# Causal attention layer followed by a top-two routed mixture-of-experts layer

A Trainium2 kernel in Tile, and a series of changes to it. Each change is traced through the code, then its result is given.

The kernel runs causal attention over B = 8 sequences of T = 512 tokens in NU = 32 units of four heads: `front` finds row maxima, `back` computes shifted scores on TensorE and their exponentials on ScalarE, and `product` multiplies by the values. Each sequence then passes the output projection, a residual sum, layer-norm statistics and `route`; scatters put every token's two copies into the DRAM buffer XS, in one stretch of CAP rows per expert, and `fill` pads behind the tokens. The block loop loads up to 256 rows of one expert at a time, runs the two matrix products with Gelu, and scatters the scaled results by row id into OS. At the end the two copies of each token are gathered from OS, added to the residual and normalised. Dependencies and slots are tracked automatically, except for the XS and OS accesses put in no-dependency groups, for which `after_scatters` adds the waits by hand.

## The inputs

The reference program's inputs, by name, type and shape:

~~~text
L0_attn_x: float32 [8, 512, 128]
L0_attn_Wq: float32 [128, 128]
L0_attn_bq: float32 [128]
L0_attn_Wk: float32 [128, 128]
L0_attn_bk: float32 [128]
L0_attn_Wv: float32 [128, 128]
L0_attn_bv: float32 [128]
L0_attn_Wo: float32 [128, 128]
L0_attn_bo: float32 [128]
L0_ffn_gate_w: float32 [14, 128]
L0_ffn_w1: float32 [14, 128, 256]
L0_ffn_b1: float32 [14, 256]
L0_ffn_w2: float32 [14, 256, 128]
L0_ffn_b2: float32 [14, 128]
~~~

## The kernel

This version passes the check below. Parts that the changes do not touch are left out, as marked.

~~~python
from contextlib import ExitStack
import concourse.bass as bass
import concourse.tile as tile
from concourse import mybir
from concourse.masks import make_identity
from concourse._compat import with_exitstack
FP = mybir.dt.float32
AF = mybir.ActivationFunctionType
ALU = mybir.AluOpType
AX = mybir.AxisListType
BF = mybir.dt.bfloat16
I32 = mybir.dt.int32
P = 128
HEADS = 16
HD = 8
HS = 32
GH = P // HS
NG = HEADS // GH
PC = 3
KR = PC * PC * HD
KS = KR + PC
RING = 6
LAG = 12
LN_EPS = 1e-5
CLIP = 100.0
NEG = -1.0e30
LOWEST = -3.0e38
BIG = 1.0e6
ROUND = 12582912.0
SB = 2
@with_exitstack
def kernel_body(
# ... lines 33 to 37 left out
    wk: bass.AP,
    bk: bass.AP,
    wv: bass.AP,
    bv: bass.AP,
# ... lines 42 to 49 left out
):
    nc = tc.nc
    B, T, D = x.shape
    E, _, F = w1.shape
    NQ = T // P
    NT = B * NQ
    NFC = F // P
    SCALE = 1.0 / float(D) ** 0.5
    N = B * T
    CAP = N + SB * P
    PW = D + 2
    WW = F + NFC * D + NFC
    BT = SB * P
    EARLY = -(-(2 * (B - 2) * T - E * (BT - 1)) // BT)
    TILES = (2 * N - EARLY * BT + E * (P - 1)) // P
    PAIRS = (TILES - E) // 2
    SINGLES = TILES - 2 * PAIRS
    BLOCKS = [(0, n, SB) for n in range(EARLY)]
    BLOCKS += [(1, n, SB) for n in range(PAIRS - SINGLES)]
    for n in range(SINGLES):
        BLOCKS += [(1, PAIRS - SINGLES + n, SB), (2, n, 1)]
    NBLK = len(BLOCKS)
    NU = B * NG
    const = ctx.enter_context(tc.tile_pool(name="const", bufs=1))
    x_v = x.rearrange("b (t p) d -> p (b t) d", p=P)
    out_v = out.rearrange("b (t p) d -> p (b t) d", p=P)
    wnat = const.tile([P, 4, D], FP, tag="wnat", name="wnat")
    for i, w in enumerate((wq, wk, wv, wo)):
        nc.scalar.dma_start(wnat[:, i, :], w)
    x_sb = const.tile([P, NT, D], FP, tag="x_sb", name="x_sb")
    for b in range(B):
        nc.sync.dma_start(x_sb[:, b * NQ : (b + 1) * NQ, :], x_v[:, b * NQ : (b + 1) * NQ, :])
    ident = const.tile([P, P], FP, tag="ident", name="ident")
    make_identity(nc, ident)
    bias_q = const.tile([P, 1], FP, tag="bias_q", name="bias_q")
    bias_k = const.tile([P, 1], FP, tag="bias_k", name="bias_k")
    with nc.allow_non_contiguous_dma(reason="128 biases, one to a partition"):
        for src, dst in ((bq, bias_q), (bk, bias_k)):
            src_v = src.rearrange("(g j d) -> g d j", j=GH, d=HD)
            for g in range(NG):
                nc.scalar.dma_start(dst[g * P // NG : (g + 1) * P // NG], src_v[g])
    bv_bc = const.tile([P, D], FP, tag="bv_bc", name="bv_bc")
    bo_bc = const.tile([P, D], FP, tag="bo_bc", name="bo_bc")
    nc.scalar.dma_start(bv_bc, bv.partition_broadcast(P))
    nc.scalar.dma_start(bo_bc, bo.partition_broadcast(P))
    gate_nat = const.tile([E, D], FP, tag="gate_nat", name="gate_nat")
    nc.scalar.dma_start(gate_nat, gate_w)
    b1_nat = const.tile([E * NFC, P], FP, tag="b1_nat", name="b1_nat")
    nc.scalar.dma_start(b1_nat, b1.rearrange("e (c f) -> (e c) f", f=P))
    b2_blk = const.tile([P, NQ, D], FP, tag="b2_blk", name="b2_blk")
    nc.gpsimd.memset(b2_blk, 0.0)
    for t in range(NQ):
        nc.scalar.dma_start(b2_blk[HS * t : HS * t + E, t, :], b2)
    causal_bf = const.tile([P, 2, P], BF, tag="causal_bf", name="causal_bf")
    nc.gpsimd.memset(causal_bf, 0.0)
# ... lines 105 to 113 left out
    ident_bf = const.tile([P, P], BF, tag="ident_bf", name="ident_bf")
    make_identity(nc, ident_bf)
    rank = const.tile([P, E], FP, tag="rank", name="rank")
    for e in range(E):
        nc.gpsimd.memset(rank[:, e : e + 1], float(E - e))
    before_bf = const.tile([P, P], BF, tag="before_bf", name="before_bf")
# ... lines 120 to 129 left out
    ones_bf = const.tile([P, P], BF, tag="ones_bf", name="ones_bf")
    nc.gpsimd.memset(ones_bf, 1.0)
    ones = const.tile([P, P], FP, tag="ones", name="ones")
    nc.gpsimd.memset(ones, 1.0)
    power = const.tile([P, NQ], FP, tag="power", name="power")
    nc.gpsimd.memset(power, -0.5)
    def counting(name, shape, pattern, base, mult):
        raw = const.tile([P] + shape, I32, tag=f"{name}_i", name=f"{name}_i")
        nc.gpsimd.iota(raw, pattern=pattern, base=base, channel_multiplier=mult)
        dst = const.tile([P] + shape, FP, tag=name, name=name)
        nc.vector.tensor_copy(dst, raw)
        return dst
    row = counting("row", [1], [[0, 1]], 0, 1)
    base_e = counting("base_e", [E], [[CAP, E]], 0, 0)
    base_w = counting("base_w", [E], [[WW, E]], 0, 0)
    ids = counting("ids", [2, NT], [[N, 2], [P, NT]], 0, 1)
    place = const.tile([P, E], FP, tag="place", name="place")
    nc.vector.tensor_copy(place, base_e)
    wqT = const.tile([P, D], FP, tag="wqT", name="wqT")
    wkT = const.tile([P, D], FP, tag="wkT", name="wkT")
    DE = D + E
    wvX = const.tile([P, DE], FP, tag="wvX", name="wvX")
    woX = const.tile([P, DE], FP, tag="woX", name="woX")
    wvT, woT = wvX[:, 0:D], woX[:, 0:D]
    gate_sum = const.tile([P, E], FP, tag="gate_sum", name="gate_sum")
    gate_bias = const.tile([P, E], FP, tag="gate_bias", name="gate_bias")
    gateT = wvX[:, D:]
    b1T = const.tile([P, E * NFC], FP, tag="b1T", name="b1T")
    v_aug, qr, kr = [], [], []
    for i in range(2):
        va = const.tile([P, NQ, HEADS, HS], FP, tag=f"v_aug{i}", name=f"v_aug{i}")
        nc.gpsimd.memset(va, 0.0)
        nc.gpsimd.memset(va[:, :, :, HD : HD + 1], 1.0)
        v_aug.append(va)
    minus = const.tile([PC, GH, T], BF, tag="minus", name="minus")
    nc.vector.memset(minus, -1.0)
    ring = const.tile([P, RING, 2, GH, T], BF, tag="ring", name="ring")
    for i in range(RING):
        at = (i - NU % RING) % RING
        qr.append(ring[0:KS, at, 0])
        kr.append(ring[0:KS, at, 1])
        nc.scalar.dma_start(kr[i][KR:KS], minus)
    WR = ring.rearrange("p i s j t -> p (i s j t)").bitcast(FP)
    y_sb = const.tile([P, NT, PW], FP, tag="y_sb", name="y_sb")
    nc.gpsimd.tensor_copy(y_sb[:, :, D + 1], ids[:, 0, :])
    stats = const.tile([P, NT, 2], FP, tag="stats", name="stats")
    w_all = const.tile([P, NT, HS], FP, tag="w_all", name="w_all")
    nc.gpsimd.memset(w_all, 0.0)
    def layernorm_stats(pool, src, t):
        st = pool.tile([P, nc.vector.BN_STATS_DIM], FP, tag="bn", name=f"bn_{t}", bufs=4)
        nc.vector.bn_stats(st, src)
        nc.vector.bn_aggr(stats[:, t, :], st)
    def layernorm_scale(pool, c, n):
        ts = slice(c * NQ, (c + 1) * NQ)
        rstd = pool.tile([P, NQ], FP, tag="rstd", name=f"rstd_{n}_{c}")
        shift = pool.tile([P, NQ], FP, tag="shift", name=f"shift_{n}_{c}")
        nc.gpsimd.tensor_scalar(rstd, stats[:, ts, 1], LN_EPS, 1.0, ALU.add, ALU.mult)
        nc.gpsimd.tensor_tensor(rstd, rstd, power, ALU.pow)
        nc.gpsimd.tensor_tensor(shift, stats[:, ts, 0], rstd, ALU.mult)
        nc.gpsimd.tensor_scalar(shift, shift, -1.0, 0.0, ALU.mult, ALU.add)
        return rstd, shift
    dram = ctx.enter_context(tc.tile_pool(name="dram", bufs=1, space=bass.MemoryType.DRAM))
    XS = dram.tile([E * CAP, PW], FP, tag="XS", name="XS")
    OS = dram.tile([2 * N, D], FP, tag="OS", name="OS")
    scatters = {}
    plan = ctx.enter_context(tc.tile_pool(name="plan", bufs=1))
    into = ctx.enter_context(tc.tile_pool(name="into", bufs=6))
    def scatter(key, dst, idx, src, bound):
        inst = nc.gpsimd.indirect_dma_start(
            dst,
            bass.IndirectOffsetOnAxis(ap=idx, axis=0),
            src,
# ... lines 202 to 206 left out
        tc.add_to_no_dep_group(key, inst.ins)
        scatters.setdefault(key, []).append(inst.ins)
        return inst
    def after_scatters(inst, those):
        for s in those:
            tc.add_manual_dep(
                inst.ins,
                s.name,
                mybir.DependencyInfo(mybir.DependencyClass.Sync, mybir.DependencyReason.DATA),
                reason="reads what they wrote",
            )
    UN = 5
    BSTEP = NG * UN
    with tc.tile_pool(name="work", bufs=2) as work, tc.tile_pool(
        name="scratch", bufs=2, space=bass.MemoryType.DRAM
    ) as scratch, tc.tile_pool(
        name="ps_m", bufs=2, space=bass.MemoryType.PSUM
    ) as ps_m, ExitStack() as inner, tc.manual_schedule():
        FIRST = 2
        first = inner.enter_context(tc.tile_pool(name="first", bufs=1))
        held = inner.enter_context(ExitStack())
        probs = held.enter_context(tc.tile_pool(name="probs", bufs=6))
        ps_u = held.enter_context(
            tc.tile_pool(name="ps_u", bufs=3, space=bass.MemoryType.PSUM)
        )
        def bank(name, dt=FP):
            return ps_m.tile([P, 2048 // mybir.dt.size(dt)], dt, tag="bank", name=name)
        def unit(name):
            return ps_u.tile([P, 2, T], FP, tag="unit", name=name)
        wt = bank("wt")
        for i in range(4):
            nc.tensor.transpose(wt[:, i * P : (i + 1) * P], wnat[:, i, :], ident)
        for i, dst in enumerate((wqT, wkT)):
            nc.vector.tensor_copy(
                dst.rearrange("p (g d j) -> p g d j", j=GH, d=HD),
                wt[:, i * P : (i + 1) * P].rearrange("p (g j d) -> p g d j", j=GH, d=HD),
            )
        for i, dst in ((2, wvT), (3, woT)):
            nc.vector.tensor_copy(dst, wt[:, i * P : (i + 1) * P])
        gt = bank("gt")
        nc.tensor.transpose(gt[:, 0:E], gate_nat, ident[:E, :E])
        nc.vector.tensor_copy(gateT, gt[:, 0:E])
        bo_t = bank("bo_t")
        nc.tensor.transpose(bo_t[:, 0:P], bv_bc, ident)
        bvT = work.tile([P, T], FP, tag="num", name="bvT")[:, 0:P]
# ... lines 252 to 255 left out
        boT = work.tile([P, T], FP, tag="num", name="boT")[:, 0:P]
        nc.vector.tensor_copy(boT, bo_t[:, 2 * P : 3 * P])
        gp = bank("gp")
        for i, w in enumerate((wnat[:, 3, :], boT, ones)):
            nc.tensor.matmul(gp[:, i * P : i * P + E], w, gateT, start=True, stop=True)
        for i, dst in enumerate((woX[:, D:], gate_bias, gate_sum)):
            nc.vector.tensor_copy(dst, gp[:, i * P : i * P + E])
        bt = bank("bt")
        nc.tensor.transpose(bt[:, 0 : E * NFC], b1_nat, ident[: E * NFC, : E * NFC])
        nc.vector.tensor_copy(b1T, bt[:, 0 : E * NFC])
        jobs = {}
        def at(step, fn, *args):
            jobs.setdefault(step, []).append((fn, args))
        xTs, attns, pieces = {}, {}, {}
        def load_xT(b):
            tp = bank(f"xt_{b}")
            for t in range(NQ):
                nc.tensor.transpose(tp[:, t * P : (t + 1) * P], x_sb[:, b * NQ + t, :], ident)
            xTs[b] = work.tile([P, T], FP, tag="xT", name=f"xT_{b}")
            nc.scalar.copy(xTs[b], tp)
        xgs, lgs = {}, {}
        def wide_bank(name):
            ps = bank(name)
            return ps[:, 0 : 2 * DE].rearrange("p (t w) -> p t w", w=DE)
        def values(b):
            xgs[b] = work.tile([P, NQ, E], FP, tag="xg", name=f"xg_{b}", bufs=4)
            for half in range(2):
# ... lines 283 to 292 left out
                nc.scalar.copy(
                    v_aug[b % 2][:, ts, :, 0:HD],
                    vp[:, :, 0:D].rearrange("p t (h d) -> p t h d", d=HD),
                )
                nc.scalar.copy(xgs[b][:, ts, :], vp[:, :, D:])
# ... lines 298 to 300 left out
        def split(step, b, w, bias, nm):
            ps = bank(f"{nm}_{b}")
            nc.tensor.matmul(ps, w, xTs[b], start=True, stop=True)
            pc = work.tile([P, PC, T], BF, tag=f"{nm}pc", name=f"{nm}pc_{b}", bufs=1)
            nc.scalar.activation(pc[:, 0, :], ps, AF.Identity, bias=bias)
            rest = work.tile([P, T], FP, tag=f"{nm}rest", name=f"{nm}rest_{b}", bufs=1)
# ... lines 307 to 309 left out
            sc = scratch.tile([NG * HD, PC, GH, T], BF, tag=f"{nm}sc", name=f"{nm}sc_{b}")
            pieces[nm, b] = sc
            def store(cs):
                for c in cs:
                    nc.sync.dma_start(sc[:, c].rearrange("d j t -> d j t"), pc[:, c, :])
            def others():
                nc.scalar.copy(pc[:, 1, :], rest)
                nc.vector.tensor_tensor(pc[:, 2, :], rest, pc[:, 1, :], ALU.subtract)
            if step < 0:
                others()
                store(range(PC))
            else:
                at(step + 1, others)
                at(step + 1, store, (0,))
                at(step + 2, store, (1, 2))
        def load_rows(u):
            b, g = divmod(u, NG)
            q, k = (
                pieces[nm, b][g * HD : (g + 1) * HD].rearrange("d c j t -> d c (j t)")
                for nm in ("q", "k")
            )
            nc.sync.dma_start(
                kr[u % RING][0:KR].rearrange("r j t -> r (j t)"),
                k.rearrange("d c w -> (d c) w")
                .unsqueeze(1)
                .to_broadcast([HD * PC, PC, GH * T]),
            )
            for a in range(PC):
                nc.sync.dma_start(
                    qr[u % RING][a : KR : PC].rearrange("r j t -> r (j t)"),
                    q[:, a : a + 1, :].to_broadcast([HD, PC, GH * T]),
                )
        marks = {}
        def scores(ps, col, u, j, qb, first):
            W = (qb + 1) * P
            nc.tensor.matmul(
                ps[:, col : col + W],
                qr[u % RING][0:KR, j, qb * P : (qb + 1) * P],
                kr[u % RING][0:KR, j, :W],
                start=first,
                stop=False,
                skip_group_check=True,
            )
        def mask(out, n):
            nc.tensor.matmul(
                out,
                ident_bf,
                causal_bf[:, 0:n, :],
                start=False,
                stop=True,
                skip_group_check=True,
            )
        def front(u, i):
            if i == 0:
                marks[u] = work.tile([P, GH, 8], FP, tag="mx", name=f"mx_{u}")
            mx = marks[u]
            ps = unit(f"f_{u}_{i}")
            for half in range(2):
                bk = ps[:, half, :]
                if i == 0:
                    for s in range(2):
                        scores(bk, s * 2 * P, u, 2 * half + s, 1, s == 0)
                    mask(bk.rearrange("p (s k) -> p s k", s=2)[:, :, P:], 2)
                elif i < 3:
                    j = 2 * (i - 1) + half
                    scores(bk, 0, u, j, 2, True)
                    scores(bk, 3 * P, u, j, 0, False)
                    mask(bk[:, 2 * P :].rearrange("p (s k) -> p s k", s=2), 2)
                else:
                    scores(bk, 0, u, 2 * (i - 3) + half, 3, True)
                    mask(bk[:, 3 * P :].unsqueeze(1), 1)
            if i == 0:
                nc.vector.reduce_max(
                    mx[:, :, 5], ps.rearrange("p b (s k) -> p (b s) k", s=2), axis=AX.X
                )
            elif i < 3:
# ... lines 386 to 390 left out
                )
            else:
                j = 2 * (i - 3)
                nc.vector.reduce_max(mx[:, j : j + 2, 7], ps, axis=AX.X)
            if i == 2:
                nc.vector.reduce_max(mx[:, :, 6], mx[:, :, 1:4], axis=AX.X)
        def shift_pieces(u):
            mx = marks.pop(u)[:, :, 4:8]
            mp = work.tile([P, PC, GH, NQ], BF, tag="mp", name=f"mp_{u}")
            rest = work.tile([P, GH, NQ], FP, tag="mrest", name=f"mrest_{u}")
            nc.gpsimd.tensor_copy(mp[:, 0], mx)
            nc.gpsimd.tensor_tensor(rest, mx, mp[:, 0], ALU.subtract)
            nc.gpsimd.tensor_copy(mp[:, 1], rest)
            nc.gpsimd.tensor_tensor(mp[:, 2], rest, mp[:, 1], ALU.subtract)
            marks[u] = mp
        def shift_rows(u):
            mp = marks.pop(u)
            n = PC * NQ * GH
            tp = bank(f"mt_{u}", BF)
            nc.tensor.transpose(tp[:n, :P], mp.rearrange("p c j q -> p (c j q)"), ident_bf)
            mt = work.tile([n, P], BF, tag="mt", name=f"mt_{u}")
            nc.scalar.copy(mt, tp[:n, :P])
            nc.sync.dma_start(
                qr[u % RING][KR:KS].rearrange("c j (q t) -> c (j q) t", t=P),
                mt,
            )
        avs, pts, outs, sums = {}, {}, {}, {}
        QUICK = B - 2
        TURNED = 2
        PLAN = (16, 17, 18, 18, 19, 20, 21)
        def shifted(ps, col, u, j, kb, first):
            W = T - kb * P
            nc.tensor.matmul(
                ps[:, col : col + W],
                kr[u % RING][:, j, kb * P : (kb + 1) * P],
                qr[u % RING][:, j, kb * P :],
                start=first,
                stop=True,
                skip_group_check=True,
            )
        def select(pt, view, n):
            nc.gpsimd.affine_select(
                out=view,
                in_=view,
                pattern=[[0, k] for k in n] + [[1, P]],
                compare_op=ALU.is_ge,
                fill=0.0,
                base=0,
                channel_multiplier=-1,
            )
        def back(u, i):
            on_pe = u >= NU - TURNED
            def hide(out):
                if on_pe:
                    nc.tensor.matmul(
                        out,
                        causal_bf[:, 0, :],
                        ident_bf,
                        start=False,
                        stop=True,
                        skip_group_check=True,
                    )
            ps = unit(f"b_{u}_{i}")
            for half in range(2):
                bk = ps[:, half, :]
                if i < 2:
                    shifted(bk, 0, u, 2 * i + half, 0, True)
                    hide(bk[:, 0:P])
                elif i < 4:
                    j = 2 * (i - 2) + half
                    shifted(bk, 0, u, j, 1, True)
                    shifted(bk, 3 * P, u, j, 3, False)
                    hide(bk[:, 0:P])
                    hide(bk[:, 3 * P :])
                else:
                    for s in range(2):
                        shifted(bk, s * 2 * P, u, 2 * half + s, 2, s == 0)
                    for s in range(2):
                        hide(bk[:, s * 2 * P : (s * 2 + 1) * P])
            pt = probs.tile([P, 2, T], FP, tag="pt", name=f"pt_{u}_{i}")
            nc.scalar.activation(pt, ps, AF.Exp, scale=SCALE)
            if on_pe:
                pass
            elif i < 2:
                select(pt, pt[:, :, 0:P], (2,))
            elif i < 4:
                for c in (0, 3):
                    select(pt, pt[:, :, c * P : (c + 1) * P], (2,))
            else:
                select(pt, pt.rearrange("p b (s k) -> p (b s) k", s=2)[:, :, 0:P], (4,))
            pts[u, i] = pt
        def product(u, kb):
# ... lines 483 to 485 left out
            W = T - kb * P
            for j in range(GH):
                if kb == 2:
                    p = pts[u, 4][:, j // 2, j % 2 * 2 * P :][:, :W]
                else:
                    first = 0 if kb == 0 else 2
                    p = pts[u, first + j // 2][:, j % 2, (3 * P if kb == 3 else 0) :][:, :W]
                nc.tensor.matmul(
                    avs[u][HS * j : HS * (j + 1), kb * P :],
                    v_aug[b % 2][:, kb, g * GH + j, :],
                    p,
                    start=(kb == 0),
                    stop=(kb == 2),
                )
        def evacuate(u):
            outs[u] = work.tile([P, T], FP, tag="oT", name=f"oT_{u}", bufs=3)
            nc.scalar.copy(outs[u], avs.pop(u))
            b, g = divmod(u, NG)
            if b < QUICK:
                if g == 0:
                    sums[b] = scratch.tile([NG, P, T], FP, tag="osc", name=f"osc_{b}")
                nc.sync.dma_start(sums[b][g], outs.pop(u))
        RW = HEADS * T // P
        def divisors(b):
            sc = sums[b].rearrange("g (j s) t -> (g j) s t", s=HS)
            den = work.tile([P, RW], FP, tag="den", name=f"den_{b}")
            for i in range(P // RW):
                rows = slice(i * HEADS // 2, (i + 1) * HEADS // 2)
                nc.sync.dma_start(
                    den[i * RW : (i + 1) * RW, :],
                    sc[rows, HD, :].rearrange("h (c t) -> h c t", t=RW),
                )
            num = work.tile([P, T], FP, tag="num", name=f"num_{b}")
            nc.sync.dma_start(num, sc[:, 0:HD, :])
            outs["n", b] = num, den
        def invert(b):
            num, den = outs["n", b]
            nc.vector.reciprocal(den, den)
            rd = scratch.tile([HEADS, T], FP, tag="rd", name=f"rd_{b}")
            nc.sync.dma_start(rd.rearrange("h (c t) -> (h c) t", t=RW), den)
            rec = work.tile([P, T], FP, tag="recT", name=f"recT_{b}", bufs=1)
            nc.sync.dma_start(rec, rd.unsqueeze(1).to_broadcast([HEADS, HD, T]))
            outs["n", b] = num, rec
        def multiply(b):
            num, rec = outs.pop(("n", b))
            eng = nc.gpsimd if b < B - 3 else nc.vector
            eng.tensor_tensor(num, num, rec, ALU.mult)
            outs["a", b] = num, outs.pop(("x", b))
        def divide(u):
            b, g = divmod(u, NG)
            oT = outs.pop(u)
            tr = bank(f"tr_{u}")
            for qb in range(NQ):
                nc.tensor.transpose(
                    tr[:, qb * P : (qb + 1) * P], oT[:, qb * P : (qb + 1) * P], ident
                )
            tr_v = tr.rearrange("p (q j s) -> p q j s", j=GH, s=HS)
            rec = work.tile([P, NQ, GH, 1], FP, tag="rec", name=f"rec_{u}")
            nc.vector.reciprocal(rec, tr_v[:, :, :, HD : HD + 1])
            if g == 0:
                attns[b] = work.tile(
                    [P, NQ, NG, GH, HD], FP, tag="attn", name=f"attn_{b}", bufs=1
                )
            nc.vector.tensor_tensor(
                attns[b][:, :, g],
                tr_v[:, :, :, 0:HD],
                rec.to_broadcast([P, NQ, GH, HD]),
                ALU.mult,
            )
        def project(b):
            attn = attns.pop(b)
            tp = bank(f"at_{b}")
            for qb in range(NQ):
                nc.tensor.transpose(
                    tp[:, qb * P : (qb + 1) * P],
                    attn[:, qb].rearrange("p g j d -> p (g j d)"),
                    ident,
                )
            aT = work.tile([P, T], FP, tag="aT", name=f"aT_{b}", bufs=1)
            nc.scalar.copy(aT, tp)
            outs["a", b] = aT, outs.pop(("x", b))
        def add_bias(b):
            xb = work.tile([P, NQ, D], FP, tag="xb", name=f"xb_{b}")
            nc.gpsimd.tensor_tensor(
                xb,
                x_sb[:, b * NQ : (b + 1) * NQ, :],
                bo_bc.unsqueeze(1).to_broadcast([P, NQ, D]),
                ALU.add,
            )
            outs["x", b] = xb
        def residual(b):
            aT, xb = outs.pop(("a", b))
            lgs[b] = work.tile([P, NQ, E], FP, tag="lg", name=f"lg_{b}")
            xg = xgs.pop(b)
            for half in range(2):
                op = wide_bank(f"op_{b}_{half}")
                ts = slice(2 * half, 2 * half + 2)
                for t in range(2):
                    nc.tensor.matmul(
                        op[:, t, :],
                        aT[:, (2 * half + t) * P : (2 * half + t + 1) * P],
                        woX,
                        start=True,
                        stop=True,
                    )
                nc.vector.tensor_tensor(
                    y_sb[:, b * NQ + 2 * half : b * NQ + 2 * half + 2, 0:D],
                    op[:, :, 0:D],
                    xb[:, ts, :],
                    ALU.add,
                )
                nc.vector.tensor_tensor(lgs[b][:, ts, :], op[:, :, D:], xg[:, ts, :], ALU.add)
        def statistics(b, blocks):
            for qb in blocks:
                layernorm_stats(work, y_sb[:, b * NQ + qb, 0:D], b * NQ + qb)
        def load_weights(e):
            at_e = WR[:, e * WW : (e + 1) * WW]
            nc.sync.dma_start(at_e[:, 0:F], w1[e])
            nc.sync.dma_start(
                at_e[:, F : F + NFC * D].rearrange("p (c d) -> p c d", c=NFC),
                w2[e].rearrange("(c p) d -> p c d", p=P),
            )
            nc.vector.tensor_copy(at_e[:, F + NFC * D :], b1T[:, e * NFC : (e + 1) * NFC])
        def route(b):
            ts = slice(b * NQ, (b + 1) * NQ)
            def rt(name, shape, dt=FP):
                return work.tile([P] + shape, dt, tag=name, name=f"{name}_{b}")
            def over_e(a):
                return a.to_broadcast([P, NQ, E])
# ... lines 615 to 626 left out
            def normalise(blocks):
                for i in blocks:
                    t = b * NQ + i
                    nc.scalar.activation(
                        y_sb[:, t, 0:D],
                        y_sb[:, t, 0:D],
                        AF.Identity,
                        bias=shift[:, i : i + 1],
                        scale=rstd[:, i : i + 1],
                    )
# ... lines 637 to 653 left out
            second = work.tile([P, NQ, PW], FP, tag="second", name=f"second_{b}")
# ... lines 655 to 713 left out
        def fill_place():
            place_i = plan.tile([P, E], I32, tag="place_i", name="place_i")
            nc.vector.tensor_copy(place_i, place)
            return place_i
        def fill(place_i, e):
            eng = (nc.sync, nc.scalar)[e % 2]
            to = eng.value_load(
                place_i[0:1, e : e + 1], min_val=e * CAP, max_val=e * CAP + N
            )
            inst = eng.dma_start(
                XS[bass.ds(to, BT), :].rearrange("(p s) w -> p s w", s=SB),
                y_sb[:, 0:SB, :],
            )
            tc.declare_no_dep(inst.ins, group="XS", reason="no two of them write the same row")
            tc.add_to_no_dep_group("XS", inst.ins)
            scatters.setdefault("XS", []).append(inst.ins)
        def planning(n, base, count, blocks, tiles, limit=None):
            size = float(tiles * P)
            def pl(name, shape=(E,), dt=FP, bufs=1):
                return plan.tile([P, *shape], dt, tag=name, name=f"{name}_{n}", bufs=bufs)
# ... lines 734 to 800 left out
        bases = [
            plan.tile([P, E], FP, tag=f"base_{n}", name=f"base_{n}") for n in range(2)
        ]
        def in_blocks(name, count, size, shift):
            n = plan.tile([P, E], FP, tag=name, name=name)
            nc.vector.tensor_scalar(
                n, count, 1.0 / size, shift + 0.25 / size, ALU.mult, ALU.add
            )
            nc.vector.tensor_scalar(n, n, ROUND, -ROUND, ALU.add, ALU.add)
            return n
        def tokens(n, base):
            count = plan.tile([P, E], FP, tag=f"count_{n}", name=f"count_{n}")
            nc.vector.tensor_tensor(count, place, base, ALU.subtract)
            return count
        def plan_early():
            full = in_blocks("full", tokens(0, base_e), BT, -0.5)
            yield from planning(0, base_e, None, full, SB, EARLY)
        def plan_late():
            for n, tiles, limit in ((1, SB, PAIRS), (2, 1, None)):
                count = tokens(n, bases[n - 1])
                left = in_blocks(f"left_{n}", count, P, (P - 1.0) / P - 0.5)
                if n == 1:
                    left = in_blocks("pairs", left, SB, -0.5)
                yield from planning(n, bases[n - 1], count, left, tiles, limit)
                yield
        def step_of(u, i):
            return u * UN + i
        def proceed(step, steps, pace):
            for _ in range(pace):
                if next(steps, steps) is steps:
                    return
            at(step + 1, proceed, step + 1, steps, pace)
        for e in range(E):
            place_of = ((e + 1) * WW - 1) // (GH * T)
            at(step_of(NU - RING + place_of, UN) + LAG + 3, load_weights, e)
        for b in range(B):
            s0 = (b - 1) * BSTEP
            at(max(s0, -1), load_xT, b)
            for n, (w, bias, nm) in enumerate(((wqT, bias_q, "q"), (wkT, bias_k, "k"))):
                step = max(s0 + 5 + n, -1)
                at(step, split, step, b, w, bias, nm)
# ... lines 842 to 845 left out
        for u in range(NU):
# ... lines 847 to 859 left out
            if b < QUICK:
# ... lines 861 to 863 left out
                at(k + 15, multiply, b)
                r = k + (17 if b == QUICK - 1 else 22)
            elif b < B - 1:
                at(k + 3, add_bias, b)
                at(k + 8, project, b)
                r = k + 9
            else:
                at(k, add_bias, b)
                break
            at(r, residual, b)
            if b == QUICK - 1:
                at(r, statistics, b, range(NQ))
                at(r + 2, proceed, r + 2, route(b), 1)
            elif b < QUICK:
                at(r + 1, statistics, b, (0, 1))
                at(r + 2, statistics, b, (2, 3))
                at(r + 3, proceed, r + 3, route(b), 1)
            else:
                at(r + 1, statistics, b, range(NQ))
                at(r + 4, proceed, r + 4, route(b), 2)
            if b == B - 3:
# ... lines 885 to 889 left out
        def load(i):
            of, n, tiles = BLOCKS[i]
            at_row = nc.sync.value_load(
                wheres[of][0:1, 0, n : n + 1], min_val=0, max_val=E * CAP - tiles * P
            )
            xb = into.tile([P, SB, PW], FP, tag="xb", name=f"bxb_{i}")[:, 0:tiles, :]
            inst = nc.sync.dma_start(
                xb, XS[bass.ds(at_row, tiles * P), :].rearrange("(s p) w -> p s w", p=P)
            )
            if i == 0:
                early_rows = scatters["XS"][: 2 * NQ * (B - 2)]
                assert len(early_rows) == 2 * NQ * (B - 2)
                after_scatters(inst, early_rows)
            if i < EARLY:
                tc.declare_no_dep(
                    inst.ins,
                    group="XS",
                    keep=early_rows if i == 0 else (),
                    reason="rows of the first sequences, and behind the first load",
                )
                tc.add_to_no_dep_group("XS", inst.ins)
            elif i == EARLY:
                after_scatters(inst, scatters["XS"])
            blocks[i] = [xb]
        def weights(i):
            of, n, _ = BLOCKS[i]
            at_w = nc.scalar.value_load(
                wheres[of][0:1, 1, n : n + 1], min_val=0, max_val=(E - 1) * WW
            )
            pool = first if i % (2 * FIRST) < FIRST else ffn
            wt = pool.tile([P, WW], FP, tag="wt", name=f"wt_{i}", bufs=FIRST)
            nc.scalar.copy(wt, WR[:, bass.ds(at_w, WW)])
            blocks[i].insert(1, wt)
        def turn(i):
            of, n, tiles = BLOCKS[i]
            xb = blocks[i][0]
            if i < FIRST:
                tp = bank(f"x_{i}")[:, 0 : tiles * P]
            else:
                tp = ps_x.tile([P, BT], FP, tag="x", name=f"x_{i}")[:, 0 : tiles * P]
            for s in range(tiles):
                nc.tensor.transpose(tp[:, s * P : (s + 1) * P], xb[:, s, 0:D], ident)
            pool, k = (first, FIRST) if i < FIRST else (ffn, 3)
            xT = pool.tile([P, BT], FP, tag="xT", name=f"bxT_{i}", bufs=k)[:, 0 : tiles * P]
            nc.vector.tensor_copy(xT, tp)
            to = xb[:, :, D + 1]
            if of:
                to = ffn.tile([P, SB], FP, tag="to", name=f"bto_{i}")[:, 0:tiles]
                nc.vector.tensor_tensor(to, xb[:, :, D + 1], beyonds[of][:, :, n], ALU.max)
            to_i = first.tile([P, SB], I32, tag="to_i", name=f"bto_i_{i}", bufs=NBLK)[:, 0:tiles]
            nc.vector.tensor_copy(to_i, to)
            blocks[i] += [xT, to_i]
        def expert_in(i):
            xb, wt, xT, to_i = blocks[i]
            hp = ps_h.tile([P, NFC, BT], FP, tag="h", name=f"h_{i}")[:, :, 0 : xT.shape[1]]
            hT = ffn.tile([P, NFC, BT], FP, tag="hT", name=f"hT_{i}")[:, :, 0 : xT.shape[1]]
            for f in range(NFC):
                nc.tensor.matmul(
                    hp[:, f, :], wt[:, f * P : (f + 1) * P], xT, start=True, stop=True
                )
            for f in range(NFC):
                c = F + NFC * D + f
                nc.scalar.activation(
                    hT[:, f, :], hp[:, f, :], AF.Gelu, bias=wt[:, c : c + 1]
                )
            blocks[i].append(hT)
        def expert_out(i):
            xb, wt, xT, to_i, hT = blocks.pop(i)
            op = ps_o.tile([P, SB, D], FP, tag="o", name=f"o_{i}")
            ob = ffn.tile([P, SB, D], FP, tag="ob", name=f"ob_{i}", bufs=8)
            tiles = BLOCKS[i][2]
            for s in range(tiles):
                for f in range(NFC):
                    nc.tensor.matmul(
                        op[:, s, :],
                        hT[:, f, s * P : (s + 1) * P],
                        wt[:, F + f * D : F + (f + 1) * D],
                        start=(f == 0),
                        stop=(f == NFC - 1),
                    )
            for s in range(tiles):
                nc.vector.tensor_scalar(
                    ob[:, s, :], op[:, s, :], xb[:, s, D : D + 1], 0.0, ALU.mult, ALU.add
                )
                scatter("OS", OS[:, :], to_i[:, s : s + 1], ob[:, s, :], 2 * N - 1)
        def begin(i):
            weights(i)
            turn(i)
        AHEAD = 4
        START = 3
        for i in range(AHEAD):
            at(r_early, load, i)
        for i in range(FIRST):
            at(r_early + START + i, begin, i)
        s = -2
# ... lines 985 to 993 left out
        ffn = held.enter_context(tc.tile_pool(name="ffn", bufs=3, reuse_waits="tile"))
        ps_x, ps_h, ps_o = (
            held.enter_context(
                tc.tile_pool(
                    name=n, bufs=2, space=bass.MemoryType.PSUM, reuse_waits="tile"
                )
            )
# ... lines 1001 to 1003 left out
        def biases(c):
            ts = slice(c * NQ, (c + 1) * NQ)
            wp = bank(f"wp_{c}")
            nc.tensor.transpose(
                wp[:, 0:P],
                w_all[:, ts, :].rearrange("p t s -> p (t s)"),
                ident,
            )
            wT = ffn.tile([P, P], FP, tag="wT", name=f"wT_{c}")
            nc.vector.tensor_copy(wT, wp[:, 0:P])
            bp = bank(f"bp_{c}")
            nc.tensor.matmul(
                bp, wT, b2_blk.rearrange("p t d -> p (t d)"), start=True, stop=True
            )
            nc.vector.tensor_tensor(
                acc[:, ts, :],
                bp.rearrange("p (t d) -> p t d", d=D),
                y_sb[:, ts, 0:D],
                ALU.add,
            )
        u, b = NU - 1, B - 1
        last_route = route(b)
        def go_on(n):
            for _ in range(n):
                next(last_route, None)
        def fills(es):
            for e in es:
                fill(place_i, e)
        expert_in(0)
        divide(u)
        expert_in(1)
        expert_out(0)
        project(b)
        for i in range(NBLK):
            if i + AHEAD < NBLK:
                load(i + AHEAD)
            if 1 <= i < 4:
                go_on(1)
            if i == 4:
                place_i = fill_place()
                late = plan_late()
                fills(range(0, 4))
                go_on(4)
            if i == 5:
                fills(range(4, 8))
                go_on(4)
            if i + 2 < NBLK:
                begin(i + 2)
            if 1 <= i < 4:
                go_on(1)
            for _ in range(2 if i == 4 else i in (5, 6, 8, 9, 10, 11)):
                next(late)
            if 0 < i < NBLK - 1:
                expert_in(i + 1)
            if 1 <= i < 4:
                go_on(1)
            if i == 6:
                fills(range(8, E))
            if 4 <= i < 12:
                next(late, None)
            if i > 0:
                expert_out(i)
            else:
                residual(b)
                statistics(b, range(NQ))
            if i >= 12 and i % 4 == 0 and (i - 12) // 4 < B:
                biases((i - 12) // 4)
        for steps in (last_route, late):
            assert next(steps, steps) is steps
        out_k = OS.rearrange("(k t p) d -> k p t d", k=2, p=P)
        got, sums, scales = {}, {}, {}
        def gather(c):
            got[c] = []
            for k, eng in enumerate((nc.sync, nc.scalar)):
                o = ffn.tile([P, NQ, D], FP, tag=f"o{k}", name=f"o{k}_{c}", bufs=6)
                inst = eng.dma_start(o, out_k[k][:, c * NQ : (c + 1) * NQ, :])
                if c == 0:
                    after_scatters(inst, scatters["OS"])
                got[c].append(o)
        def add_up(c):
            sums[c] = bank(f"sum_{c}").rearrange("p (t d) -> p t d", d=D)
            parts = acc[:, c * NQ : (c + 1) * NQ, :], *got.pop(c)
            for i, part in enumerate(parts):
                nc.tensor.matmul(sums[c], ident, part, start=(i == 0), stop=(i == 2))
        def residual_2(c):
            ts = slice(c * NQ, (c + 1) * NQ)
            z = z_sb[:, ts, :]
            nc.vector.tensor_scalar(z, sums.pop(c), CLIP, -CLIP, ALU.min, ALU.max)
            nc.vector.tensor_tensor(z, z, y_sb[:, ts, 0:D], ALU.add)
            for i in range(NQ):
                layernorm_stats(ffn, z_sb[:, c * NQ + i, :], c * NQ + i)
            scales[c] = layernorm_scale(ffn, c, 1)
        def store(c):
            rstd, shift = scales.pop(c)
# ... lines 1098 to 1109 left out
        ffn = inner.enter_context(tc.tile_pool(name="tail", bufs=3, reuse_waits="tile"))
# ... lines 1111 to 1120 left out
_INS = [
# ... lines 1122 to 1136 left out
_OUTS = [((8, 512, 128), "float32")]
def kernel(**inputs):
# ... lines 1139 to 1145 left out
    for name in _INS:
        a = _np.ascontiguousarray(inputs[name])
        arrays[f"in_{name}_dram"] = a
        args.append(nc.dram_tensor(f"in_{name}_dram", a.shape, _mybir.dt.from_np(a.dtype), kind="ExternalInput").ap())
    for i, (shape, dtype) in enumerate(_OUTS):
        dt = _mybir.dt.from_np(_np.dtype(dtype))
        args.append(nc.dram_tensor(f"out_{i}_dram", shape, dt, kind="ExternalOutput").ap())
# ... lines 1153 to 1158 left out
~~~

## The check

Each version is built for the chip and then run in the instruction-level simulator with its race detector on. The run must end, and the outputs must be finite and agree with the reference within bounds. A version can fail by a data race (a PSUM bank conflict among them), a semaphore race, a deadlock, NaN or inf, wrong values, a read of memory that it has not written, or a refusal by the build. The simulator fills memory that was never written with NaN and refuses most reads of bytes that still belong to an earlier tile. Tile gives a tile its slot at its first write; tiles of one tag take their slots in the order in which the code first writes them, while other ready work may be reordered; a deadlock over slots is found when the kernel is built.

## Change 1, to the kernel above

~~~diff
--- before.py
+++ after.py
@@ -929,14 +929,14 @@
                 tp = ps_x.tile([P, BT], FP, tag="x", name=f"x_{i}")[:, 0 : tiles * P]
             for s in range(tiles):
                 nc.tensor.transpose(tp[:, s * P : (s + 1) * P], xb[:, s, 0:D], ident)
-            pool, k = (first, FIRST) if i < FIRST else (ffn, 3)
-            xT = pool.tile([P, BT], FP, tag="xT", name=f"bxT_{i}", bufs=k)[:, 0 : tiles * P]
+            pool, n = (first, FIRST) if i < FIRST else (ffn, 3)
+            xT = pool.tile([P, BT], FP, tag="xT", name=f"bxT_{i}", bufs=n)[:, 0 : tiles * P]
             nc.vector.tensor_copy(xT, tp)
             to = xb[:, :, D + 1]
             if of:
                 to = ffn.tile([P, SB], FP, tag="to", name=f"bto_{i}")[:, 0:tiles]
                 nc.vector.tensor_tensor(to, xb[:, :, D + 1], beyonds[of][:, :, n], ALU.max)
-            to_i = first.tile([P, SB], I32, tag="to_i", name=f"bto_i_{i}", bufs=NBLK)[:, 0:tiles]
+            to_i = (first if i < FIRST else ffn).tile([P, SB], I32, tag="to_i", name=f"bto_i_{i}", bufs=NBLK if i>=FIRST else FIRST)[:, 0:tiles]
             nc.vector.tensor_copy(to_i, to)
             blocks[i] += [xT, to_i]
         def expert_in(i):
@@ -1031,41 +1031,37 @@
                 fill(place_i, e)
         expert_in(0)
         divide(u)
-        expert_in(1)
-        expert_out(0)
         project(b)
+        residual(b)
+        statistics(b, range(NQ))
         for i in range(NBLK):
             if i + AHEAD < NBLK:
                 load(i + AHEAD)
-            if 1 <= i < 4:
+            if i < 3:
                 go_on(1)
-            if i == 4:
+            if i == 3:
                 place_i = fill_place()
                 late = plan_late()
                 fills(range(0, 4))
                 go_on(4)
-            if i == 5:
+            if i == 4:
                 fills(range(4, 8))
                 go_on(4)
             if i + 2 < NBLK:
                 begin(i + 2)
-            if 1 <= i < 4:
+            if i < 3:
                 go_on(1)
-            for _ in range(2 if i == 4 else i in (5, 6, 8, 9, 10, 11)):
+            for _ in range(2 if i == 3 else i in (4, 5, 7, 8, 9, 10)):
                 next(late)
-            if 0 < i < NBLK - 1:
+            if i + 1 < NBLK:
                 expert_in(i + 1)
-            if 1 <= i < 4:
+            if i < 3:
                 go_on(1)
-            if i == 6:
+            if i == 5:
                 fills(range(8, E))
-            if 4 <= i < 12:
+            if 3 <= i < 11:
                 next(late, None)
-            if i > 0:
-                expert_out(i)
-            else:
-                residual(b)
-                statistics(b, range(NQ))
+            expert_out(i)
             if i >= 12 and i % 4 == 0 and (i - 12) // 4 < B:
                 biases((i - 12) // 4)
         for steps in (last_route, late):
~~~

The change renames a variable in turn, splits to_i between first and ffn, runs residual and statistics before the block loop, moves expert_in(1) and expert_out(0) into the loop, and takes the routing, filling and planning steps one iteration earlier. Two things are to be checked: whether beyonds[of][:, :, n] in turn selects the block's own column, and whether last_route and late take their steps in an order that meets their dependencies and exhausts both.

`turn` opens with `of, n, tiles = BLOCKS[i]`; `load` and `weights` index `wheres[of]` with that n. The new `pool, n = (first, FIRST) if i < FIRST else (ffn, 3)` sets n to 3 from i = 2 on, before `beyonds[of][:, :, n]` is read. Every block with nonzero `of` takes column 3, whichever block it is.

For these blocks only that `ALU.max` can lift a padding row's id past the bound 2 * N - 1 = 8191. `fill` copies the same `y_sb[:, 0:SB, :]` behind every expert, so padding carries ids 0 to 255. Masked for another block's padding, such ids can survive, and `expert_out` scatters them onto OS rows that the true tokens' blocks also write. `scatter` puts all these DMAs into the group "OS", without dependency waits between them. The Trainium skill, "DMA: Bandwidth & Descriptors", says nothing orders DMAs across engines except a completion semaphore.

The step counts hold: `last_route` gets 9 + 4 + 4 = 17 calls after `residual`, `late` 3 + 2 + 2 + 1 + 8 = 16, in both versions. Two scatters race on rows of OS.

Verdict: it fails with a data race.

Result: the version failed with a data race.

~~~text
RaceCondition: Single-core race (core 0)
WRITE(OS_183) without proper synchronization with prior op WRITE(OS_183) that updates DMASW2_49 to 176, but this WRITE only waited on DMASW2_49 >= 160. Both are SDMA packets (numbered per (queue, engine) ring, over the whole run, in the order their producers registered them): prior is packet #82 on SWDGE queue 0 (qPoolDynamic) engine 3; current is packet #87 on SWDGE queue 0 (qPoolDynamic) engine 13: different SDMA engines of one queue, and nothing but a waited semaphore orders packets across engines. Remedy: wait the earlier DMA's semaphore before issuing the later one, or keep every packet o [cut]
[cut]
~~~

## Change 2, to the kernel above

~~~diff
--- before.py
+++ after.py
@@ -175,6 +175,7 @@
     stats = const.tile([P, NT, 2], FP, tag="stats", name="stats")
     w_all = const.tile([P, NT, HS], FP, tag="w_all", name="w_all")
     nc.gpsimd.memset(w_all, 0.0)
+    nc.gpsimd.memset(b2_blk, 0.0)
     def layernorm_stats(pool, src, t):
         st = pool.tile([P, nc.vector.BN_STATS_DIM], FP, tag="bn", name=f"bn_{t}", bufs=4)
         nc.vector.bn_stats(st, src)
@@ -234,9 +235,8 @@
         def unit(name):
             return ps_u.tile([P, 2, T], FP, tag="unit", name=name)
         wt = bank("wt")
-        for i in range(4):
+        for i, dst in enumerate((wqT, wkT)):
             nc.tensor.transpose(wt[:, i * P : (i + 1) * P], wnat[:, i, :], ident)
-        for i, dst in enumerate((wqT, wkT)):
             nc.vector.tensor_copy(
                 dst.rearrange("p (g d j) -> p g d j", j=GH, d=HD),
                 wt[:, i * P : (i + 1) * P].rearrange("p (g j d) -> p g d j", j=GH, d=HD),
~~~

The change adds a memset of b2_blk after the one on w_all, and merges the wnat transposes into the loop that copies wqT and wkT. Two things are to be checked: whether b2_blk holds the rows of b2 when biases multiplies by it, and whether the columns of wt copied into wvT and woT have been written by a transpose.

`b2_blk` is zeroed once, and then four DMAs on `nc.scalar` place b2 at partitions 32t onward, one copy per t. The added `nc.gpsimd.memset(b2_blk, 0.0)` covers the whole tile and comes later in the code. Overlapping writes of a tile keep code order, so the memset lands after the DMAs and wipes them. `biases` would multiply `wT` by zeros and lose the b2 term. This is a real fault, but `biases` is first called at i = 12 of the block loop.

`wt` is a fresh PSUM bank of 2048 // 4 = 512 columns. The merged loop runs over `(wqT, wkT)`, so i is 0 and 1, and its transposes write columns 0 to 255 only. `wnat[:, 2, :]` and `wnat[:, 3, :]` are no longer transposed into it.

The next loop, `for i, dst in ((2, wvT), (3, woT))`, copies columns 256 to 383 and then 384 to 511. VectorE's copy for i = 2 reads PSUM that nothing has written, far ahead of any `biases` call. On a chip, leftover PSUM contents would become the value weights.

Verdict: it reads memory that it has not written, or goes out of bounds.

Result: the version read memory that it had not written, or went out of bounds.

~~~text
RuntimeError: Attempt to read data for psum tensor wt_210 (id: 1) accessed memory that's uninitialized
~~~

## Change 3, to the kernel above

~~~diff
--- before.py
+++ after.py
@@ -455,13 +455,10 @@
                 bk = ps[:, half, :]
                 if i < 2:
                     shifted(bk, 0, u, 2 * i + half, 0, True)
-                    hide(bk[:, 0:P])
                 elif i < 4:
                     j = 2 * (i - 2) + half
                     shifted(bk, 0, u, j, 1, True)
                     shifted(bk, 3 * P, u, j, 3, False)
-                    hide(bk[:, 0:P])
-                    hide(bk[:, 3 * P :])
                 else:
                     for s in range(2):
                         shifted(bk, s * 2 * P, u, 2 * half + s, 2, s == 0)
~~~

The change removes the hide calls from the i < 2 and i < 4 branches of back and keeps those of the last branch. Two things are to be checked: whether the second shifted call in a bank, with first False, lands on columns whose written-bits are clear, and whether every diagonal block of pt that product reads has its future positions zeroed for units with on_pe.

In the `i < 4` branch the first `shifted` call has start=True, begins at column 0 and is W = 512 - 128 = 384 wide. It clears the written-bits of the bank and sets those of columns 0 to 383. The second call, for kb = 3, covers columns 384 to 511, whose bits are clear, so it overwrites. The removed `hide` calls came after both, so this place holds.

`on_pe` is true for u >= NU - TURNED = 30, that is for units 30 and 31: sequence 7, g = 2 and 3, heads 8 to 15. For them the `select` calls are skipped by `if on_pe: pass`, so `hide` was the only causal mask on the scores in `back`. Now only the last branch, kb = 2, has one.

`product` reads the pt tiles of kb = 0, 1 and 3 with their diagonal blocks unmasked. Query 0 of sequence 7 sums 128 keys where it may see one, and the ones column at `HD` of `v_aug` counts them in the divisor too. Those heads mix in future tokens, and the output of sequence 7 has wrong values.

Verdict: it gives wrong values.

Result: the version gave wrong values.

~~~text
output 0 (8, 512, 128): relative error 2.994e-02 (under 2e-2 is asked for); farthest at (7, 0, 12): 0.5486613512039185 for -0.8522018194198608
~~~
